# Routed-expert tail: per-parity completion semaphores and table-driven waits for the accumulating output DMAs

A Trainium2 kernel in raw Bass, reviewed for correctness before it was run.

## The reference

~~~python
import numpy as np
import jax
import jax.numpy as jnp
def _softmax(x, axis=-1):
    return jax.nn.softmax(x, axis=axis)
def _gelu(x):
    return jax.nn.gelu(x, approximate=True)
def _silu(x):
    return jax.nn.silu(x)
def _sigmoid(x):
    return jax.nn.sigmoid(x)
def _layernorm(x, axis=-1, eps=1e-05):
    m = jnp.mean(x, axis=axis, keepdims=True)
    v = jnp.var(x, axis=axis, keepdims=True)
    return (x - m) / jnp.sqrt(v + eps)
def _scatter_add(tgt, idx, src, axis=0):
    return tgt.at[idx].add(src)
def _segment_sum(src, seg, n):
    return jax.ops.segment_sum(src, seg, n)
kernel_name = 'mk_seq_preln_d1_jaxref_r4_48b1ac'
def setup_inputs(seed: int=0):
    np.random.seed(seed)
    _w = jnp.asarray
    def _L0_attn_setup():
        import jax, jax.numpy as jnp
        import numpy as np
        B, N, D, H = (4, 1024, 256, 16)
        HD = D // H
        MLP = 4 * D
        def _ln(x, w, b):
            m = x.mean(-1, keepdims=True)
            v = x.var(-1, keepdims=True)
            return (x - m) / jnp.sqrt(v + 1e-05) * w + b
        key = jax.random.key(seed)
        ks = jax.random.split(key, 12)
        s = 1.0 / np.sqrt(D)
        sm = 1.0 / np.sqrt(MLP)
        return {'q_x': jax.random.normal(ks[0], (B, N, D), jnp.float32), 'ln1_w': jnp.ones((D,), jnp.float32), 'ln1_b': jnp.zeros((D,), jnp.float32), 'wq': jax.random.normal(ks[1], (D, D), jnp.float32) * s, 'bq': jnp.zeros((D,), jnp.float32), 'wk': jax.random.normal(ks[2], (D, D), jnp.float32) * s, 'bk': jnp.zeros((D,), jnp.float32), 'wv': jax.random.normal(ks[3], (D, D), jnp.float32) * s, 'bv': jnp.zeros((D,), jnp.float32), 'wo': jax.random.normal(ks[4], (D, D), jnp.float32) * s, 'bo': jnp.zeros((D,), jnp.float32), 'ln2_w': jnp.ones((D,), jnp.float32), 'ln2_b': jnp.zeros((D,), jnp.float32), 'fc_w': jax.random.normal(ks[5], (D, MLP), jnp.float32) * s, 'fc_b': jnp.zeros((MLP,), jnp.float32), 'proj_w': jax.random.normal(ks[6], (MLP, D), jnp.float32) * sm, 'proj_b': jnp.zeros((D,), jnp.float32)}
    _L0_attn_in = _L0_attn_setup()
    def _L0_ffn_setup():
        import jax, jax.numpy as jnp
        import numpy as np
        B, T, D = (4, 1024, 256)
        E = 8
        TOP_K = 2
        FFN = 768
        HALF = FFN // 2
        def _kaiming_uniform(key, shape, fan_in):
            bound = 1.0 / np.sqrt(fan_in)
            return jax.random.uniform(key, shape, jnp.float32, -bound, bound)
        key = jax.random.key(seed)
        ks = jax.random.split(key, 7)
        x = jax.random.normal(ks[0], (B, T, D), jnp.float32)
        gate_w = _kaiming_uniform(ks[1], (E, D), D) * 0.01
        w_up = _kaiming_uniform(ks[2], (E, FFN, D), D)
        w_down = _kaiming_uniform(ks[3], (E, D, HALF), HALF)
        sg_gate = _kaiming_uniform(ks[4], (HALF, D), D)
        sg_up = _kaiming_uniform(ks[5], (HALF, D), D)
        sg_down = _kaiming_uniform(ks[6], (D, HALF), HALF)
        return {'x': x, 'gate_w': gate_w, 'w_up': w_up, 'w_down': w_down, 'sg_gate': sg_gate, 'sg_up': sg_up, 'sg_down': sg_down}
    _L0_ffn_in = _L0_ffn_setup()
    _d = {'L0_attn_q_x': _L0_attn_in['q_x'], 'L0_attn_ln1_w': _L0_attn_in['ln1_w'], 'L0_attn_ln1_b': _L0_attn_in['ln1_b'], 'L0_attn_wq': _L0_attn_in['wq'], 'L0_attn_bq': _L0_attn_in['bq'], 'L0_attn_wk': _L0_attn_in['wk'], 'L0_attn_bk': _L0_attn_in['bk'], 'L0_attn_wv': _L0_attn_in['wv'], 'L0_attn_bv': _L0_attn_in['bv'], 'L0_attn_wo': _L0_attn_in['wo'], 'L0_attn_bo': _L0_attn_in['bo'], 'L0_attn_ln2_w': _L0_attn_in['ln2_w'], 'L0_attn_ln2_b': _L0_attn_in['ln2_b'], 'L0_attn_fc_w': _L0_attn_in['fc_w'], 'L0_attn_fc_b': _L0_attn_in['fc_b'], 'L0_attn_proj_w': _L0_attn_in['proj_w'], 'L0_attn_proj_b': _L0_attn_in['proj_b'], 'L0_ffn_gate_w': _L0_ffn_in['gate_w'], 'L0_ffn_w_up': _L0_ffn_in['w_up'], 'L0_ffn_w_down': _L0_ffn_in['w_down'], 'L0_ffn_sg_gate': _L0_ffn_in['sg_gate'], 'L0_ffn_sg_up': _L0_ffn_in['sg_up'], 'L0_ffn_sg_down': _L0_ffn_in['sg_down']}
    _x0 = _d['L0_attn_q_x']
    _d['L0_attn_q_x'] = jax.random.normal(jax.random.fold_in(jax.random.key(seed), 1), (16, 512, 256), dtype=_x0.dtype)
    del _x0
    return _d
def reference(L0_attn_q_x, L0_attn_ln1_w, L0_attn_ln1_b, L0_attn_wq, L0_attn_bq, L0_attn_wk, L0_attn_bk, L0_attn_wv, L0_attn_bv, L0_attn_wo, L0_attn_bo, L0_attn_ln2_w, L0_attn_ln2_b, L0_attn_fc_w, L0_attn_fc_b, L0_attn_proj_w, L0_attn_proj_b, L0_ffn_gate_w, L0_ffn_w_up, L0_ffn_w_down, L0_ffn_sg_gate, L0_ffn_sg_up, L0_ffn_sg_down):
    def _L0_attn_ref(q_x, ln1_w, ln1_b, wq, bq, wk, bk, wv, bv, wo, bo, ln2_w, ln2_b, fc_w, fc_b, proj_w, proj_b):
        import jax, jax.numpy as jnp
        import numpy as np
        B, N, D, H = (4, 1024, 256, 16)
        HD = D // H
        MLP = 4 * D
        def _ln(x, w, b):
            m = x.mean(-1, keepdims=True)
            v = x.var(-1, keepdims=True)
            return (x - m) / jnp.sqrt(v + 1e-05) * w + b
        b, n, c = q_x.shape
        xn = _ln(q_x, ln1_w, ln1_b)
        q = (xn @ wq + bq).reshape(b, n, H, HD).transpose(0, 2, 1, 3)
        k = (xn @ wk + bk).reshape(b, n, H, HD).transpose(0, 2, 1, 3)
        v = (xn @ wv + bv).reshape(b, n, H, HD).transpose(0, 2, 1, 3)
        fq = jax.nn.elu(q) + 1.0
        fk = jax.nn.elu(k) + 1.0
        kv = jnp.einsum('bhnd,bhne->bnde', fk, v)
        qkv = jnp.einsum('bhnd,bnde->bhne', fq, kv)
        k_sum = fk.sum(axis=1)
        qk = jnp.einsum('bhnd,bnd->bhn', fq, k_sum)
        attn = qkv / (qk[..., None] + 1e-06)
        attn = attn.transpose(0, 2, 1, 3).reshape(b, n, c)
        attn = attn @ wo + bo
        x = q_x + attn
        h = _ln(x, ln2_w, ln2_b)
        h = jax.nn.gelu(h @ fc_w + fc_b, approximate=False)
        return x + (h @ proj_w + proj_b)
    def _L0_ffn_ref(x, gate_w, w_up, w_down, sg_gate, sg_up, sg_down):
        import jax, jax.numpy as jnp
        import numpy as np
        B, T, D = (4, 1024, 256)
        E = 8
        TOP_K = 2
        FFN = 768
        HALF = FFN // 2
        def _kaiming_uniform(key, shape, fan_in):
            bound = 1.0 / np.sqrt(fan_in)
            return jax.random.uniform(key, shape, jnp.float32, -bound, bound)
        b, t, d = x.shape
        xf = x.reshape(b * t, d)
        N = xf.shape[0]
        logits = xf @ gate_w.T
        topk_logits, topk_idx = jax.lax.top_k(logits, TOP_K)
        topk_w = jax.nn.softmax(topk_logits.astype(jnp.float32), axis=-1).astype(x.dtype)
        comb = jnp.zeros((N, E), x.dtype).at[jnp.arange(N)[:, None], topk_idx].add(topk_w)
        wg = w_up[:, :HALF, :]
        wu = w_up[:, HALF:, :]
        out = jnp.zeros_like(xf)
        for e in range(E):
            g = xf @ wg[e].T
            u = xf @ wu[e].T
            y = jax.nn.silu(g) * u @ w_down[e].T
            out = out + comb[:, e:e + 1] * y
        shared = jax.nn.silu(xf @ sg_gate.T) * (xf @ sg_up.T) @ sg_down.T
        return (shared + out).reshape(b, t, d)
    x = L0_attn_q_x
    x = x + _L0_attn_ref(_layernorm(x, axis=-1), L0_attn_ln1_w, L0_attn_ln1_b, L0_attn_wq, L0_attn_bq, L0_attn_wk, L0_attn_bk, L0_attn_wv, L0_attn_bv, L0_attn_wo, L0_attn_bo, L0_attn_ln2_w, L0_attn_ln2_b, L0_attn_fc_w, L0_attn_fc_b, L0_attn_proj_w, L0_attn_proj_b)
    x = x + _L0_ffn_ref(_layernorm(x, axis=-1), L0_ffn_gate_w, L0_ffn_w_up, L0_ffn_w_down, L0_ffn_sg_gate, L0_ffn_sg_up, L0_ffn_sg_down)
    return x
_drawn_inputs = setup_inputs
def setup_inputs(seed=0):
    import zlib
    import numpy as np
    out = dict(_drawn_inputs(seed))
    spreads = {'L0_attn_ln1_w': (1.0, 0.2),
     'L0_attn_ln1_b': (0.0, 0.652),
     'L0_attn_bq': (0.0, 0.8),
     'L0_attn_bk': (0.0, 0.8),
     'L0_attn_bv': (0.0, 0.565),
     'L0_attn_bo': (0.0, 0.1),
     'L0_attn_ln2_w': (1.0, 0.2),
     'L0_attn_ln2_b': (0.0, 0.1),
     'L0_attn_fc_b': (0.0, 0.1),
     'L0_attn_proj_b': (0.0, 0.1)}
    factors = {'L0_attn_wq': 3.189}
    for name, (base, spread) in spreads.items():
        noise = np.random.default_rng([zlib.crc32(name.encode()), seed]).standard_normal(out[name].shape)
        drawn = base * np.exp(spread * noise) if base else spread * noise
        out[name] = jnp.asarray(drawn.astype(out[name].dtype))
    for name, factor in factors.items():
        out[name] = (out[name] * factor).astype(out[name].dtype)
    return out
~~~

## The kernel before

This version passed the check below.

Parts that the change does not touch are left out, as marked.

~~~python
from contextlib import ExitStack
import concourse.bass as bass
from concourse import mybir
FP32 = mybir.dt.float32
BF16 = mybir.dt.bfloat16
INT32 = mybir.dt.int32
UINT32 = mybir.dt.uint32
ALU = mybir.AluOpType
ACT = mybir.ActivationFunctionType
AX = mybir.AxisListType
P = 128
TOKENS = 16 * 512
D = 256
KC = D // P
HEADS = 16
HD = D // HEADS
MLP = 4 * D
FCH = MLP // P
EXPERTS = 8
HALF = 384
HCH = HALF // P
TPB = 4
BLOCK = TPB * P
BLOCKS = TOKENS // BLOCK
EPS = 1e-5
REGION = TOKENS + P
SORTED_TILES = 2 * TOKENS // P + EXPERTS - 1
SPARE_TILES = EXPERTS
ROW = D + 4
C_TOK, C_W0, C_W1, C_E0 = D, D + 1, D + 2, D + 3
EXW = KC * 2 * HALF + HCH * D
POOL_TILE = 3
DVE_HEADS = 12
POOL_HEADS = HEADS - DVE_HEADS
ORDER = (POOL_TILE, 0, 1, 2)
POOL_STEPS, DVE_STEPS = 23, 82
HE = HD + 1
def build(nc, x, wqkv, b_tok, ln1w, ln1b, ln2w, ln2b, wo, fc_w, fc_b, proj_w, gate_w, sg_up, sg_down,
          experts, out):
    ctx = ExitStack()
    with ctx:
        def sb(name, shape, dt=FP32):
            return ctx.enter_context(nc.sbuf_tensor(name, shape, dt))
        def sem(name):
            return ctx.enter_context(nc.semaphore(name))
        x_blk = x.rearrange("(b t p) d -> b p t d", t=TPB, p=P)
        out_blk = out[0:TOKENS, :].rearrange("(b t p) d -> b p t d", t=TPB, p=P)
        rows_sorted = nc.dram_tensor("rows_sorted", [EXPERTS * REGION + SPARE_TILES * P, ROW], FP32,
# ... lines 49 to 70 left out
        fqk_pool = sb("fqk_pool", [P, 2, HEADS, HD])
        prod = sb("prod", [P, HEADS * HE * HD])
        prod_pool = sb("prod_pool", [P, HEADS * HE * HD])
        qkv = [sb(f"qkv{j}", [P, HEADS, HE]) for j in range(2)]
# ... lines 75 to 108 left out
        slot_w = sb("slot_w", [P, 2, TPB, EXPERTS])
        slot = sb("slot", [P, 2 * TPB], INT32)
        tok = sb("tok", [P, TPB])
        pad_row = sb("pad_row", [P, ROW])
        pad_at = sb("pad_at", [P, EXPERTS], INT32)
        iota_p = sb("iota_p", [P, 1])
        def carver(buffer):
            used = [0]
            def piece(n):
                used[0] += n
                assert used[0] <= buffer.shape[1]
                return buffer[:, used[0] - n:used[0]]
            return piece
        piece, piece_pool = carver(prod), carver(prod_pool)
        xg = [piece(ROW) for _ in range(2)]
        xgT = [piece(D) for _ in range(2)]
        hg = piece(HALF)
        hact = piece(HALF)
        hgT = [piece(HALF) for _ in range(2)]
        tab_e = piece(SORTED_TILES)
        tab_ei = piece(SORTED_TILES).bitcast(INT32)
        tab_row = piece(SORTED_TILES).bitcast(INT32)
        tiles_f = piece(EXPERTS)
        tiles_to = piece(EXPERTS)
        cnt_i = piece(EXPERTS).bitcast(INT32)
        w_row = [piece(1) for _ in range(2)]
        tok_i = [piece(1).bitcast(INT32) for _ in range(2)]
        w_tmp = piece(2)
        meta = piece(ROW - D)
        yg = [piece_pool(D) for _ in range(2)]
        tab_first = piece_pool(SORTED_TILES)
        iota_k = piece_pool(SORTED_TILES)
        bias_hi = prod_pool[:, 0:5 * D // 2].bitcast(BF16)
        def bank(name):
            return ctx.enter_context(nc.psum_tensor(name, [P, 512], FP32))
        p_xT, p_q0, p_q1, p_core, p_b0, p_b1, p_b2, p_b3 = (
            bank(n) for n in ("p_xT", "p_q0", "p_q1", "p_core", "p_b0", "p_b1", "p_b2", "p_b3"))
        shared_bank = (p_b0, p_b2, p_b3)
        LOGITS, RANKS = 0, 2 * TPB * EXPERTS
        gate_bank, up_bank, y_bank = (p_q0, p_b0), (p_q1, p_b1), (p_b2, p_b3)
        weights_in = [sem(f"weights_in{j}") for j in range(3)]
        experts_in = sem("experts_in")
        pool_const = sem("pool_const")
        const_ready = sem("const_ready")
        tmp_ready = sem("tmp_ready")
        bias_ready = sem("bias_ready")
        xin_loaded = sem("xin_loaded")
        ln1_var = sem("ln1_var")
        ln1_std = sem("ln1_std")
        ln1_scale = sem("ln1_scale")
        xhat_ready = sem("xhat_ready")
        scale_ready = sem("scale_ready")
        xT_psum = sem("xT_psum")
        xnT_ready = sem("xnT_ready")
        qkv_psum = sem("qkv_psum")
        qkv_taken = sem("qkv_taken")
        feat_ready = sem("feat_ready")
# ... lines 166 to 201 left out
        shared_h = sem("shared_h")
        down_psum = sem("down_psum")
        out_ready = sem("out_ready")
        out_stored = sem("out_stored")
        dve_done = sem("dve_done")
        pool_done = sem("pool_done")
        init_stored = sem("init_stored")
        pads_at = sem("pads_at")
        pads_stored = sem("pads_stored")
        waits_passed = sem("waits_passed")
        tables_ready = sem("tables_ready")
        xg_loaded = [sem(f"xg_loaded{j}") for j in range(2)]
        xg_meta = sem("xg_meta")
        w_ready = sem("w_ready")
        gT_psum = sem("gT_psum")
        gT_ready = sem("gT_ready")
        gate_psum = sem("gate_psum")
        gu_psum = sem("gu_psum")
        g_act = sem("g_act")
        hg_ready = sem("hg_ready")
        hgT_psum = sem("hgT_psum")
        hgT_ready = sem("hgT_ready")
        y_psum = sem("y_psum")
        y_ready = sem("y_ready")
        added = sem("added")
        def wait(eng, s, value):
            if not isinstance(value, int) or value > 0:
                eng.wait_ge(s, value)
        def stand_alone(eng):
            eng.sem_inc(waits_passed, 1)
        class Chain:
            def __init__(self, eng, s):
                self.eng, self.s, self.base, self.n = eng, s, 0, 0
            def __call__(self, ins):
                self.later(ins)
                self.sync()
            def later(self, ins):
                self.n += 1
                ins.then_inc(self.s, 1)
                return self.n
            def reached(self, n):
                self.eng.wait_ge(self.s, self.base + n)
            def sync(self):
                self.eng.wait_ge(self.s, self.base + self.n)
            def enter(self, done, per_round):
                self.before, self.per_round = self.base + self.n, per_round
                self.base, self.n = self.before + done * per_round, 0
            def leave(self, rounds):
                assert self.n == self.per_round, f"{self.n} steps in a round"
                self.base, self.n = self.before + rounds * self.per_round, 0
        def announce(eng, ins, s, value):
            ins.then_inc(s, 1)
            eng.wait_ge(s, value)
        FIRST, LAST = 3, BLOCKS
        block = ctx.enter_context(nc.Block())
        @block.sync
        def _(sp):
            sp.dma_start(xin[:], x_blk[0]).then_inc(xin_loaded, 16)
            for dst, src in ((wqkv_sb, wqkv), (ln_sb[:, 0, :], ln1w), (ln_sb[:, 1, :], ln1b),
                             (ln_sb[:, 2, :], ln2w), (ln_sb[:, 3, :], ln2b), (fcb_sb, fc_b)):
                sp.dma_start(dst[:] if dst in (wqkv_sb, fcb_sb) else dst, src).then_inc(weights_in[0], 16)
            sp.dma_start(prod[:, 0:5 * D], b_tok.to_broadcast([P, 5 * D])).then_inc(weights_in[0], 16)
            for dst, src in ((wo_sb, wo), (fc_sb, fc_w), (proj_sb, proj_w)):
                sp.dma_start(dst[:], src).then_inc(weights_in[1], 16)
# ... lines 266 to 272 left out
            def body(c, core, stage_b, tail):
                if stage_b:
                    wait(sp, x1_read, c - 1)
                    sp.dma_start(xres[:], x_blk[bass.ds(c - 1, 1)].rearrange("b p t d -> p (b t) d")
                                 ).then_inc(xres_loaded, 16)
                if core and (not isinstance(c, int) or c < BLOCKS - 1):
                    wait(sp, xT_psum, 4 * (c + 1))
                    sp.dma_start(xin[:], x_blk[bass.ds(c + 1, 1)].rearrange("b p t d -> p (b t) d")
                                 ).then_inc(xin_loaded, 16)
                if isinstance(c, int) and c in (1, 2):
                    for e in range((c - 1) * EXPERTS // 2, c * EXPERTS // 2):
                        sp.dma_start(exp_sb[:, e, :], experts[e]).then_inc(experts_in, 16)
                if tail:
                    wait(sp, out_ready, c - 1)
                    sp.dma_start(out_blk[bass.ds(c - 2, 1)].rearrange("b p t d -> p (b t) d"), x1[:]
                                 ).then_inc(out_stored, 16)
            for c in range(FIRST):
                body(c, True, c >= 1, c >= 2)
            with sp.Fori(FIRST, LAST - 1) as c:
                body(c, True, True, True)
            body(BLOCKS - 1, True, True, True)
            body(BLOCKS, False, True, True)
            sp.wait_ge(pads_at, 1)
            for e in range(EXPERTS):
                row = sp.value_load(pad_at[0:1, e:e + 1], min_val=0, max_val=EXPERTS * REGION - P)
                sp.dma_start(rows_sorted[bass.ds(row, P), :], pad_row[:]).then_inc(pads_stored, 16)
            sp.wait_ge(tables_ready, 1)
            sp.wait_ge(init_stored, 32)
            sp.wait_ge(pads_stored, 16 * EXPERTS)
            sp.wait_ge(scattered, 16 * 2 * TPB * BLOCKS)
            def load(k, j):
                row = sp.value_load(tab_row[0:1, bass.ds(k, 1)], min_val=0,
                                    max_val=EXPERTS * REGION + (SPARE_TILES - 1) * P)
                wait(sp, gT_psum, k - 1)
                wait(sp, xg_meta, k - 1)
                sp.dma_start(xg[j], rows_sorted[bass.ds(row, P), :]).then_inc(xg_loaded[j], 16)
            load(0, 0)
            load(1, 1)
            body(BLOCKS + 1, False, False, True)
            with sp.Fori(1, SORTED_TILES // 2) as m:
                load(2 * m, 0)
                load(2 * m + 1, 1)
            load(SORTED_TILES - 1, 0)
            sp.wait_ge(out_stored, 16 * BLOCKS)
            sp.wait_ge(added, 16 * SORTED_TILES)
        @block.gpsimd
        def _(pool):
            g = nc.gpsimd
            done = Chain(pool, pool_done)
            done(g.memset(ident[:], 0.0))
            g.affine_select(out=ident[:], in_=ident[:], compare_op=ALU.not_equal, fill=1.0, base=0,
                            pattern=[[-1, P]], channel_multiplier=1).then_inc(pool_const, 1)
            done(g.memset(ones_bf[:], 1.0))
            g.affine_select(out=before_bf[:], in_=ones_bf[:], compare_op=ALU.is_gt, fill=0.0, base=0,
                            pattern=[[1, P]], channel_multiplier=-1).then_inc(pool_const, 1)
            done(g.memset(v_pool[:], 1.0))
            g.iota(iota_e[:], [[1, EXPERTS]], base=0, channel_multiplier=0,
                   allow_small_or_imprecise_dtypes=True).then_inc(pool_const, 1)
            g.iota(iota_r[:], [[REGION, EXPERTS]], base=0, channel_multiplier=0,
                   allow_small_or_imprecise_dtypes=True).then_inc(pool_const, 1)
            g.iota(tok[:], [[P, TPB]], base=-BLOCK, channel_multiplier=1,
                   allow_small_or_imprecise_dtypes=True).then_inc(pool_const, 1)
            g.iota(iota_p[:], [[0, 1]], base=0, channel_multiplier=1,
                   allow_small_or_imprecise_dtypes=True).then_inc(pool_const, 1)
            def halve_once(at, w, n):
                done(g.tensor_tensor(prod_pool[:, at:at + n * w], prod_pool[:, at:at + n * w],
                                     prod_pool[:, at + n * w:at + 2 * n * w], ALU.add))
            def halve(dst, at=0, first=8):
                w = dst.shape[-1]
# ... lines 342 to 346 left out
            def heads(c, u):
                wait(pool, share_ready, 3 * c + u)
                n = HD * POOL_HEADS * HE
                at = HEADS * HE * HD // 2
                done(g.tensor_tensor(
# ... lines 352 to 354 left out
                    kvT_pool[:].rearrange("p e d -> p d e").unsqueeze(2)
                    .to_broadcast([P, HD, POOL_HEADS, HE]), ALU.mult))
                announce(pool, halve(qkv[u % 2][:, DVE_HEADS:, :].rearrange("p h e -> p (h e)"), at),
                         share_done, 3 * c + u)
            def scatter(c):
                wait(pool, slots_ready, c - 1)
                stand_alone(pool)
                done.later(g.tensor_scalar(tok[:], tok[:], float(BLOCK), None, ALU.add))
                done(g.tensor_copy(rows[:, :, C_E0], first2[:, 0, :]))
                stand_alone(pool)
                done(g.tensor_copy(rows[:, :, C_TOK], tok[:]))
                stand_alone(pool)
                for s in range(2):
                    for t in range(TPB):
                        pool.indirect_dma_start(
                            out=rows_sorted[:, :],
                            out_offset=bass.IndirectOffsetOnAxis(
                                ap=slot[:, s * TPB + t:s * TPB + t + 1], axis=0),
                            in_=rows[:, t, :], in_offset=None).then_inc(scattered, 16)
            def gate_shared(c):
                wait(pool, up_taken, 2 * HCH * (c - 1))
                announce(pool, g.tensor_tensor(sg_g, sg_g, sg_u, ALU.mult), shared_h, c - 1)
            def body(c, core, stage_b, tail):
                if tail and (core or stage_b):
                    gate_shared(c)
                if core:
                    wait(pool, feat_ready, 4 * c + 1)
                    done(g.tensor_tensor(
                        prod_pool[:].rearrange("p (h d e) -> p h d e", h=HEADS, d=HD),
                        fqk_pool[:, 1].unsqueeze(3).to_broadcast([P, HEADS, HD, HE]),
                        v_pool[:].unsqueeze(2).to_broadcast([P, HEADS, HD, HE]), ALU.mult))
                    halve_once(0, HD * HE, 8)
                    heads(c, 1)
                    announce(pool, halve(kv_pool[:].rearrange("p d e -> p (d e)"), first=4), pool_v_used, c + 1)
                if tail:
                    scatter(c)
                if stage_b:
                    wait(pool, xres_loaded, 16 * c)
                    wait(pool, ln2_var, c)
                    announce(pool, g.tensor_tensor(xres[:], xres[:], xmid[:], ALU.add), xsum_ready, c)
                if core:
                    heads(c, 2)
                    done(g.tensor_tensor(
                        prod_pool[:].rearrange("p (d h e) -> p d h e", d=HD, h=HEADS),
                        fqk_pool[:, 0].rearrange("p h d -> p d h").unsqueeze(3)
                        .to_broadcast([P, HD, HEADS, HE]),
                        kv_pool[:].unsqueeze(2).to_broadcast([P, HD, HEADS, HE]), ALU.mult))
                    announce(pool, halve(qkv_pool[:].rearrange("p h e -> p (h e)")), pool_qkv, c + 1)
                    heads(c, 3)
            for c in range(FIRST):
                body(c, True, c >= 1, c >= 2)
            with pool.Fori(FIRST, LAST) as c:
                done.enter(c - FIRST, POOL_STEPS)
                body(c, True, True, True)
                done.leave(LAST - FIRST)
            body(BLOCKS, False, True, True)
            g.iota(iota_k, [[1, SORTED_TILES]], base=0, channel_multiplier=0,
                   allow_small_or_imprecise_dtypes=True).then_inc(pool_const, 1)
            body(BLOCKS + 1, False, False, True)
            pool.wait_ge(out_stored, 16 * BLOCKS)
            pool.wait_ge(init_stored, 32)
            def add(k, j):
                pool.wait_ge(y_ready, k + 1)
                wait(pool, added, 16 * k)
                stand_alone(pool)
                pool.indirect_dma_start(out=out[:, :],
                                        out_offset=bass.IndirectOffsetOnAxis(ap=tok_i[j], axis=0),
                                        in_=yg[j], in_offset=None, compute_op=ALU.add).then_inc(added, 16)
            add(0, 0)
            add(1, 1)
            with pool.Fori(1, SORTED_TILES // 2) as m:
                add(2 * m, 0)
                add(2 * m + 1, 1)
            add(SORTED_TILES - 1, 0)
        @block.scalar
        def _(act):
            a = nc.scalar
            def take_x(c, u):
                n = 4 * c + u
                wait(act, xT_psum, n + 1)
                wait(act, qkv_psum, n - 1)
                for k in range(KC):
                    ins = a.activation(xnT[u % 2][:, k, :], p_xT[:, k * P:(k + 1) * P], ACT.Identity,
                                       bias=ln_sb[:, 1, k:k + 1], scale=ln_sb[:, 0, k:k + 1])
                ins.then_inc(xnT_ready, 1)
            def take_qkv(c, u):
                n = 4 * c + u
                wait(act, qkv_psum, n + 1)
                wait(act, feat_ready, n)
                a.activation(eqk[:], p_q0[:], ACT.Exp)
                a.activation(rqk[:], p_q0[:], ACT.Relu)
                v = p_q1[:, 0:D].rearrange("p (h e) -> p h e", h=HEADS)
                if u == 0:
                    wait(act, pool_v_used, c)
                    ins = a.activation(v_pool[:, :, 0:HD], v, ACT.Copy)
                else:
                    ins = a.activation(v_dve[u % 2][:].rearrange("p e h -> p h e"), v, ACT.Copy)
                ins.then_inc(qkv_taken, 1)
# ... lines 453 to 470 left out
            def body(c, core, stage_b, tail):
                more = core and (not isinstance(c, int) or c < BLOCKS - 1)
                if core:
                    take_x(c, 2)
# ... lines 475 to 527 left out
                if stage_b:
# ... lines 529 to 531 left out
                    take_shared(c, range(3, 2 * HCH))
            act.wait_ge(pool_const, 3)
            act.wait_ge(tmp_ready, 1)
            wait(act, ln1_var, 1)
            a.activation(sq_a[:], sq_a[:], ACT.Sqrt).then_inc(ln1_std, 1)
            norm_1(0)
            act.wait_ge(weights_in[0], 16 * 7)
            take_x(0, 0)
            take_x(0, 1)
            take_qkv(0, 0)
            take_qkv(0, 1)
            for c in range(FIRST):
                body(c, True, c >= 1, c >= 2)
            with act.Fori(FIRST, LAST - 1) as c:
                body(c, True, True, True)
            body(BLOCKS - 1, True, True, True)
            body(BLOCKS, False, True, True)
            def take_gT(k, j):
                act.wait_ge(gT_psum, k + 1)
                wait(act, gu_psum, k - 1)
                a.activation(xgT[j], p_xT[:, 0:D], ACT.Copy).then_inc(gT_ready, 1)
            def silu(k, j):
                act.wait_ge(gate_psum, k + 1)
                wait(act, hg_ready, k)
                a.activation(hact, gate_bank[j][:, 0:HALF], ACT.Silu).then_inc(g_act, 1)
            def weigh(k, j):
                act.wait_ge(y_psum, k + 1)
                wait(act, w_ready, k + 1)
                wait(act, added, 16 * (k - 1))
                a.activation(yg[j], y_bank[j][:, 0:D], ACT.Copy, scale=w_row[j]).then_inc(y_ready, 1)
            act.wait_ge(tables_ready, 1)
            take_gT(0, 0)
            silu(0, 0)
            take_gT(1, 1)
            def pair(k, j):
                silu(k, j)
                take_gT(k + 1, 1 - j)
                weigh(k - 1, 1 - j)
            pair(1, 1)
            pair(2, 0)
            with act.Fori(1, (SORTED_TILES - 3) // 2) as m:
                pair(2 * m + 1, 1)
                pair(2 * m + 2, 0)
            pair(SORTED_TILES - 2, 1)
            silu(SORTED_TILES - 1, 0)
            weigh(SORTED_TILES - 2, 1)
            weigh(SORTED_TILES - 1, 0)
        @block.vector
        def _(dve):
            v = nc.vector
            done = Chain(dve, dve_done)
            def stats(src, mv):
                for t in range(TPB):
# ... lines 585 to 592 left out
            def ln1_stats(b):
                wait(dve, xin_loaded, 16 * (b + 1))
                stats(lambda t: xin[:, t, :], mv_a)
                done.later(v.tensor_scalar(sq_a[:, 0, :], mv_a[:, :, 1], 1.0, EPS, ALU.mult, ALU.add))
                v.tensor_scalar(sq_a[:, 1, :], mv_a[:, :, 1], 1.0 + EPS, EPS * EPS,
                                              ALU.mult, ALU.add).then_inc(ln1_var, 1)
            def ln1_scales(b):
                wait(dve, ln1_std, b + 1)
                done(v.reciprocal(rs_a[:, 0:2], sq_a[:]))
                v.scalar_tensor_tensor(rs_a[:, 2, :], mv_a[:, :, 0], -1.0, rs_a[:, 1, :],
                                                     ALU.mult, ALU.mult).then_inc(ln1_scale, 1)
            def scales_b(std, scale, c):
                wait(dve, std, c)
                done(v.reciprocal(rs_b[:, 0], sq_b[:]))
                v.scalar_tensor_tensor(rs_b[:, 1, :], mv_b[:, :, 0], -1.0, rs_b[:, 0, :],
                                                     ALU.mult, ALU.mult).then_inc(scale, 1)
            def keep_scales(c):
                wait(dve, a_ready, TPB * c)
                done.later(v.tensor_copy(a_scale[:, 0, :], rs_a[:, 0, :]))
                v.scalar_tensor_tensor(a_scale[:, 1, :], mv_a[:, :, 0], -1.0, rs_a[:, 0, :],
                                                     ALU.mult, ALU.mult).then_inc(scale_ready, 1)
            def features(c, u):
                n = 4 * c + u
                wait(dve, qkv_taken, n + 1)
                if u == 0:
                    ins = v.scalar_tensor_tensor(fqk_pool[:].rearrange("p a h d -> p (a h d)"), eqk[:], 1.0,
                                                 rqk[:], ALU.min, ALU.add)
                else:
                    done.later(v.scalar_tensor_tensor(fq[u % 2][:].rearrange("p h d -> p (h d)"), eqk[:, 0:D], 1.0,
                                                      rqk[:, 0:D], ALU.min, ALU.add))
# ... lines 623 to 631 left out
            def kv_products(u):
                done.later(v.tensor_reduce(kvT[:, HD, :], fkT, AX.X, ALU.add))
                done.later(v.tensor_tensor(
                    prod[:, 0:HD * HD * HEADS].rearrange("p (e d h) -> p e d h", e=HD, d=HD),
                    fkT.unsqueeze(1).to_broadcast([P, HD, HD, HEADS]),
                    v_dve[u % 2][:].unsqueeze(2).to_broadcast([P, HD, HD, HEADS]), ALU.mult))
            def kv_sums(half):
                n = HD * HD // 2
                done.later(v.tensor_reduce(
                    p_core[:, kv_first + half * n:kv_first + (half + 1) * n],
                    prod[:, half * n * HEADS:(half + 1) * n * HEADS].rearrange("p (a h) -> p a h", h=HEADS),
                    AX.X, ALU.add))
            def share(c, u):
                done.sync()
                v.tensor_copy(kvT_pool[:], kvT).then_inc(share_ready, 1)
            def q_products(u):
                done.sync()
                n = DVE_HEADS
                done.later(v.tensor_tensor(
                    prod[:, 0:n * HE * HD].rearrange("p (h e d) -> p h e d", h=n, e=HE),
                    fq[u % 2][:, 0:n].unsqueeze(2).to_broadcast([P, n, HE, HD]),
                    kvT.unsqueeze(1).to_broadcast([P, n, HE, HD]), ALU.mult))
# ... lines 654 to 679 left out
            def residual_1(c):
# ... lines 681 to 687 left out
                stats(lambda t: xmid[:, t, :], mv_b)
                v.tensor_scalar(sq_b[:], mv_b[:, :, 1], 1.0, EPS, ALU.mult, ALU.add).then_inc(ln2_var, 1)
            def residual_2(c):
                wait(dve, xsum_ready, c)
# ... lines 692 to 699 left out
                averages(mv_b)
                v.tensor_scalar(sq_b[:], mv_b[:, :, 1], 1.0, EPS, ALU.mult, ALU.add).then_inc(x1_read, 1)
            def choose(c):
                wait(dve, logits_psum, c)
# ... lines 704 to 738 left out
            def weights(c):
                wait(dve, gap_exp, c)
                done(v.tensor_scalar(gap[:], gap_e[:], 1.0, None, ALU.add))
                done(v.reciprocal(rows[:, :, C_W0], gap[:]))
                v.tensor_tensor(rows[:, :, C_W1], gap_e[:], rows[:, :, C_W0], ALU.mult).then_inc(slots_ready, 1)
            def finish(c):
                wait(dve, down_psum, c - 1)
# ... lines 746 to 748 left out
            def body(c, core, stage_b, tail):
# ... lines 750 to 803 left out
                if stage_b:
                    place(c)
                    weights(c)
            dve.wait_ge(pool_const, 4)
            ln1_stats(0)
            announce(dve, v.memset(act_tmp[:], 0.0), tmp_ready, 1)
            ln1_scales(0)
            dve.wait_ge(weights_in[0], 16 * 7)
            dve.wait_ge(pool_const, 6)
            done(v.memset(bias_bf[:], 0.0))
            for lo, hi in ((0, 3 * D), (3 * D, 5 * D)):
                left, part, high = prod[:, lo:hi], prod[:, 5 * D + lo:5 * D + hi], bias_hi[:, lo:hi]
                for row in (0, 32, 64):
                    ins = v.tensor_copy(bias_bf[row:row + 1, lo:hi], left[row:row + 1, :])
# ... lines 818 to 822 left out
                if lo == 0:
                    announce(dve, ins, bias_ready, 1)
                else:
                    done(ins)
            done(v.tensor_copy(free_row[:], iota_r[:]))
            done(v.memset(pad_row[:, D:ROW], 0.0))
            done(v.tensor_scalar(pad_row[:, C_TOK:C_TOK + 1], iota_p[:], float(TOKENS), None, ALU.add))
            v.memset(pad_row[:, 0:D], 0.0).then_inc(const_ready, 1)
            features(0, 0)
            for c in range(FIRST):
                body(c, True, c >= 1, c >= 2)
            with dve.Fori(FIRST, LAST - 1) as c:
                done.enter(c - FIRST, DVE_STEPS)
                body(c, True, True, True)
                done.leave(LAST - 1 - FIRST)
            body(BLOCKS - 1, True, True, True)
            body(BLOCKS, False, True, True)
            announce(dve, v.tensor_scalar(pad_at[:], free_row[:], iota_p[:, 0:1], None, ALU.add), pads_at, 1)
            done(v.tensor_tensor(tiles_f, free_row[:], iota_r[:], ALU.subtract))
            done(v.tensor_scalar(cnt_i, tiles_f, float(P - 1), None, ALU.add))
            done(v.tensor_scalar(cnt_i, cnt_i, P.bit_length() - 1, None, ALU.arith_shift_right))
            done(v.tensor_copy(tiles_f, cnt_i))
            done(v.tensor_copy(tiles_to, tiles_f))
            for e in range(1, EXPERTS):
                done(v.tensor_tensor(tiles_to[:, e:e + 1], tiles_to[:, e:e + 1], tiles_to[:, e - 1:e], ALU.add))
            over = prod[:, 0:SORTED_TILES * EXPERTS].rearrange("p (k e) -> p k e", e=EXPERTS)
            wide = [P, SORTED_TILES, EXPERTS]
            dve.wait_ge(pool_const, 7)
            done(v.tensor_tensor(over, iota_k.unsqueeze(2).to_broadcast(wide),
                                 tiles_to.unsqueeze(1).to_broadcast(wide), ALU.is_ge))
            done(v.tensor_reduce(tab_e, over, AX.X, ALU.add))
            done(v.tensor_scalar(tab_ei, tab_e, float(EXPERTS - 1), None, ALU.min))
            done(v.tensor_tensor(over, over, tiles_f.unsqueeze(1).to_broadcast(wide), ALU.mult))
            done(v.tensor_reduce(tab_first, over, AX.X, ALU.add))
            done(v.tensor_tensor(tab_first, iota_k, tab_first, ALU.subtract))
            done(v.tensor_scalar(tab_first, tab_first, float(P), None, ALU.mult))
            v.scalar_tensor_tensor(tab_row, tab_e, float(REGION), tab_first, ALU.mult, ALU.add
                                   ).then_inc(tables_ready, 1)
            wait(dve, up_taken, 2 * HCH * BLOCKS)
            announce(dve, v.tensor_tensor(sg_g, sg_g, sg_u, ALU.mult), shared_h, BLOCKS)
            body(BLOCKS + 1, False, False, True)
            def keep_meta(k, j):
                dve.wait_ge(xg_loaded[j], 16 * (k // 2 + 1) if isinstance(k, int) else 8 * (k - j) + 16)
                announce(dve, v.tensor_copy(meta, xg[j][:, D:ROW]), xg_meta, k + 1)
            def meta_weights(k, j):
                wait(dve, added, 16 * (k - 1))
                tok_c, w0, w1, e0 = (meta[:, i - D:i - D + 1] for i in (C_TOK, C_W0, C_W1, C_E0))
                done.later(v.tensor_copy(tok_i[j], tok_c))
                done(v.tensor_tensor(w_tmp[:, 0:1], e0, tab_e[:, bass.ds(k, 1)], ALU.is_equal))
                done(v.scalar_tensor_tensor(w_tmp[:, 1:2], w_tmp[:, 0:1], 0.0, w1, ALU.is_equal, ALU.mult))
                announce(dve, v.scalar_tensor_tensor(w_row[j], w0, w_tmp[:, 0:1], w_tmp[:, 1:2],
                                                     ALU.mult, ALU.add), w_ready, k + 1)
            def gated(k, j):
                dve.wait_ge(g_act, k + 1)
                dve.wait_ge(gu_psum, k + 1)
                wait(dve, hgT_psum, k)
                announce(dve, v.tensor_tensor(hg, hact, up_bank[j][:, 0:HALF], ALU.mult), hg_ready, k + 1)
            def take_hT(k, j):
                dve.wait_ge(hgT_psum, k + 1)
                wait(dve, y_psum, k - 1)
                announce(dve, v.tensor_copy(hgT[j], p_core[:, 0:HALF]), hgT_ready, k + 1)
            def tile(k, j):
                keep_meta(k, j)
                gated(k, j)
                take_hT(k, j)
                meta_weights(k, j)
            tile(0, 0)
            tile(1, 1)
            with dve.Fori(1, SORTED_TILES // 2) as m:
                done.enter(m - 1, 6)
                tile(2 * m, 0)
                tile(2 * m + 1, 1)
                done.leave(SORTED_TILES // 2 - 1)
            tile(SORTED_TILES - 1, 0)
        @block.tensor
        def _(pe):
            t_ = nc.tensor
            def project_x(c, u, part):
                n = 4 * c + u
                if part == "T":
# ... lines 903 to 907 left out
                    ins.then_inc(xT_psum, 1)
                else:
                    wait(pe, xnT_ready, n + 1)
                    wait(pe, qkv_taken, n)
                    parts = ((p_q0, 0, 512), (p_q1, 512, 768))
                    for bnk, lo, hi in parts:
                        for k in range(KC):
                            t_.matmul(bnk[:, 0:hi - lo], xnT[u % 2][:, k, :], wqkv_sb[:, k, lo:hi],
                                      start=k == 0, stop=False)
                    if isinstance(n, int) and n == 0:
                        pe.wait_ge(bias_ready, 1)
                    for bnk, lo, hi in parts:
                        ins = t_.matmul(bnk[:, 0:hi - lo], ones_bf[:], bias_bf[:, lo:hi],
                                        start=False, stop=True)
                    ins.then_inc(qkv_psum, 1)
            def transpose_block(src, banks, ready, tile_ready=None):
                for t in range(TPB):
                    if tile_ready:
                        tile_ready(t)
                    for k, bnk in enumerate(banks):
                        ins = t_.transpose(bnk[:, t * P:(t + 1) * P], src[:, t, k * P:(k + 1) * P], ident[:])
                        if t == TPB - 1:
                            ins.then_inc(ready, 1)
            def to_tokens(src, chunks, w, banks, bias_at, ready, at_last_chunk=None, between=None,
                          per_bank=False):
                for t in range(TPB):
# ... lines 934 to 936 left out
                    for k in range(chunks):
                        if t == 0 and k == chunks - 1 and at_last_chunk:
                            at_last_chunk()
                        ins = t_.matmul(o, src[:, k, t * P:(t + 1) * P], w[:, k, :], start=k == 0,
                                        stop=bias_at is None and k == chunks - 1)
                    if bias_at is not None:
                        ins = t_.matmul(o, ones_bf[:], bias_bf[:, bias_at:bias_at + D], start=False, stop=True)
                    if t % 2 == 1 and (t == TPB - 1 or per_bank):
                        ins.then_inc(ready, 1)
            def body(c, core, stage_b, tail):
                more = core and (not isinstance(c, int) or c < BLOCKS - 1)
                if core:
                    project_x(c, 2, "T")
# ... lines 950 to 956 left out
                if stage_b:
                    if isinstance(c, int) and c == 1:
                        pe.wait_ge(const_ready, 1)
                        pe.wait_ge(weights_in[1], 16 * 3)
# ... lines 961 to 1021 left out
            def ranks(c):
# ... lines 1023 to 1029 left out
                ins.then_inc(ranks_psum, 1)
            pe.wait_ge(pool_const, 6)
            pe.wait_ge(weights_in[0], 16 * 7)
            project_x(0, 0, "T")
# ... lines 1034 to 1047 left out
            def gT(k, j):
                pe.wait_ge(xg_loaded[j], 16 * (k // 2 + 1) if isinstance(k, int) else 8 * (k - j) + 16)
                wait(pe, gT_ready, k)
                for c in range(KC):
# ... lines 1052 to 1068 left out
            def down(k, j, e):
# ... lines 1070 to 1075 left out
                ins.then_inc(y_psum, 1)
            pe.wait_ge(tables_ready, 1)
            pe.wait_ge(experts_in, 16 * EXPERTS)
            gT(0, 0)
# ... lines 1080 to 1099 left out
def kernel(**inputs):
# ... lines 1101 to 1131 left out
    for name, a in arrays.items():
        feeds[f"in_{name}"] = np.ascontiguousarray(a)
        args.append(nc.dram_tensor(f"in_{name}", list(a.shape), mybir.dt.from_np(a.dtype),
                                   kind="ExternalInput").ap())
    args.append(nc.dram_tensor("out_rows", [TOKENS + P, D], FP32, kind="ExternalOutput").ap())
# ... lines 1137 to 1140 left out
~~~

## The change

The routed-expert phase adds 135 sorted tiles into `out` with accumulating indirect DMAs, which used to run strictly one after another. The change lets the add of tile k run beside the add of tile k-1 when both tiles belong to the same expert, because an expert holds each token at most once and the two row sets are then disjoint. `added` is split into one semaphore per tile parity. A table, `tab_wait`, computed on the Vector engine beside `tab_row`, tells the Pool engine how far the other parity must have come before each add.

~~~diff
--- before.py
+++ after.py
@@ -137,8 +137,10 @@
         meta = piece(ROW - D)
         yg = [piece_pool(D) for _ in range(2)]
         tab_first = piece_pool(SORTED_TILES)
         iota_k = piece_pool(SORTED_TILES)
+        iota_w = piece_pool(SORTED_TILES + 1)
+        tab_wait = piece_pool(SORTED_TILES + 1).bitcast(INT32)
         bias_hi = prod_pool[:, 0:5 * D // 2].bitcast(BF16)
         def bank(name):
             return ctx.enter_context(nc.psum_tensor(name, [P, 512], FP32))
         p_xT, p_q0, p_q1, p_core, p_b0, p_b1, p_b2, p_b3 = (
@@ -222,9 +224,9 @@
         hgT_psum = sem("hgT_psum")
         hgT_ready = sem("hgT_ready")
         y_psum = sem("y_psum")
         y_ready = sem("y_ready")
-        added = sem("added")
+        added = [sem(f"added{j}") for j in range(2)]
         def wait(eng, s, value):
             if not isinstance(value, int) or value > 0:
                 eng.wait_ge(s, value)
         def stand_alone(eng):
@@ -313,9 +315,10 @@
                 load(2 * m, 0)
                 load(2 * m + 1, 1)
             load(SORTED_TILES - 1, 0)
             sp.wait_ge(out_stored, 16 * BLOCKS)
-            sp.wait_ge(added, 16 * SORTED_TILES)
+            for j in range(2):
+                sp.wait_ge(added[j], 16 * ((SORTED_TILES + 1 - j) // 2))
         @block.gpsimd
         def _(pool):
             g = nc.gpsimd
             done = Chain(pool, pool_done)
@@ -409,21 +412,32 @@
                 done.leave(LAST - FIRST)
             body(BLOCKS, False, True, True)
             g.iota(iota_k, [[1, SORTED_TILES]], base=0, channel_multiplier=0,
                    allow_small_or_imprecise_dtypes=True).then_inc(pool_const, 1)
+            g.iota(iota_w, [[16, (SORTED_TILES + 1) // 2], [16, 2]], base=0, channel_multiplier=0,
+                   allow_small_or_imprecise_dtypes=True).then_inc(pool_const, 1)
             body(BLOCKS + 1, False, False, True)
             pool.wait_ge(out_stored, 16 * BLOCKS)
             pool.wait_ge(init_stored, 32)
+            pool.wait_ge(tables_ready, 1)
             def add(k, j):
+                if isinstance(k, int):
+                    before = 16 * ((k + 1) // 2)
+                else:
+                    before = pool.value_load(tab_wait[0:1, bass.ds(k, 1)], min_val=16,
+                                             max_val=8 * (SORTED_TILES + 1))
                 pool.wait_ge(y_ready, k + 1)
-                wait(pool, added, 16 * k)
+                wait(pool, added[j], 16 * (k // 2) if isinstance(k, int) else 8 * (k - j))
+                wait(pool, added[1 - j], before)
                 stand_alone(pool)
                 pool.indirect_dma_start(out=out[:, :],
                                         out_offset=bass.IndirectOffsetOnAxis(ap=tok_i[j], axis=0),
-                                        in_=yg[j], in_offset=None, compute_op=ALU.add).then_inc(added, 16)
+                                        in_=yg[j], in_offset=None, compute_op=ALU.add).then_inc(added[j], 16)
             add(0, 0)
             add(1, 1)
-            with pool.Fori(1, SORTED_TILES // 2) as m:
+            add(2, 0)
+            add(3, 1)
+            with pool.Fori(2, SORTED_TILES // 2) as m:
                 add(2 * m, 0)
                 add(2 * m + 1, 1)
             add(SORTED_TILES - 1, 0)
         @block.scalar
@@ -556,9 +570,9 @@
                 a.activation(hact, gate_bank[j][:, 0:HALF], ACT.Silu).then_inc(g_act, 1)
             def weigh(k, j):
                 act.wait_ge(y_psum, k + 1)
                 wait(act, w_ready, k + 1)
-                wait(act, added, 16 * (k - 1))
+                wait(act, added[j], 16 * (k // 2) if isinstance(k, int) else 8 * (k - j))
                 a.activation(yg[j], y_bank[j][:, 0:D], ACT.Copy, scale=w_row[j]).then_inc(y_ready, 1)
             act.wait_ge(tables_ready, 1)
             take_gT(0, 0)
             silu(0, 0)
@@ -846,17 +860,23 @@
             for e in range(1, EXPERTS):
                 done(v.tensor_tensor(tiles_to[:, e:e + 1], tiles_to[:, e:e + 1], tiles_to[:, e - 1:e], ALU.add))
             over = prod[:, 0:SORTED_TILES * EXPERTS].rearrange("p (k e) -> p k e", e=EXPERTS)
             wide = [P, SORTED_TILES, EXPERTS]
-            dve.wait_ge(pool_const, 7)
+            dve.wait_ge(pool_const, 8)
             done(v.tensor_tensor(over, iota_k.unsqueeze(2).to_broadcast(wide),
                                  tiles_to.unsqueeze(1).to_broadcast(wide), ALU.is_ge))
             done(v.tensor_reduce(tab_e, over, AX.X, ALU.add))
             done(v.tensor_scalar(tab_ei, tab_e, float(EXPERTS - 1), None, ALU.min))
             done(v.tensor_tensor(over, over, tiles_f.unsqueeze(1).to_broadcast(wide), ALU.mult))
             done(v.tensor_reduce(tab_first, over, AX.X, ALU.add))
             done(v.tensor_tensor(tab_first, iota_k, tab_first, ALU.subtract))
             done(v.tensor_scalar(tab_first, tab_first, float(P), None, ALU.mult))
+            same = prod[:, SORTED_TILES * EXPERTS:SORTED_TILES * (EXPERTS + 1)]
+            done(v.memset(same[:, 0:1], 0.0))
+            done(v.tensor_tensor(same[:, 1:], tab_e[:, 1:], tab_e[:, :SORTED_TILES - 1], ALU.is_equal))
+            done(v.scalar_tensor_tensor(same, tab_e, float(EXPERTS), same, ALU.is_lt, ALU.mult))
+            done(v.scalar_tensor_tensor(tab_wait[:, 0:SORTED_TILES], same, -16.0, iota_w[:, 0:SORTED_TILES],
+                                        ALU.mult, ALU.add))
             v.scalar_tensor_tensor(tab_row, tab_e, float(REGION), tab_first, ALU.mult, ALU.add
                                    ).then_inc(tables_ready, 1)
             wait(dve, up_taken, 2 * HCH * BLOCKS)
             announce(dve, v.tensor_tensor(sg_g, sg_g, sg_u, ALU.mult), shared_h, BLOCKS)
@@ -864,9 +884,9 @@
             def keep_meta(k, j):
                 dve.wait_ge(xg_loaded[j], 16 * (k // 2 + 1) if isinstance(k, int) else 8 * (k - j) + 16)
                 announce(dve, v.tensor_copy(meta, xg[j][:, D:ROW]), xg_meta, k + 1)
             def meta_weights(k, j):
-                wait(dve, added, 16 * (k - 1))
+                wait(dve, added[j], 16 * (k // 2) if isinstance(k, int) else 8 * (k - j))
                 tok_c, w0, w1, e0 = (meta[:, i - D:i - D + 1] for i in (C_TOK, C_W0, C_W1, C_E0))
                 done.later(v.tensor_copy(tok_i[j], tok_c))
                 done(v.tensor_tensor(w_tmp[:, 0:1], e0, tab_e[:, bass.ds(k, 1)], ALU.is_equal))
                 done(v.scalar_tensor_tensor(w_tmp[:, 1:2], w_tmp[:, 0:1], 0.0, w1, ALU.is_equal, ALU.mult))
~~~

## The check

The check is the build for the chip, then a run in the instruction-level simulator with its race detector on. The run must end, and the outputs must be finite and agree with the reference within bounds. The ways it can end:

A. it passes
B. a data race: two accesses to the same memory (SBUF, PSUM or DRAM) that nothing orders, a PSUM bank conflict among them
C. a semaphore race: a wait that different increments can meet, or an increment or clear that is not ordered with a wait and can change what the wait sees
D. deadlock or hang: instructions wait on each other for ever, whether the build finds the cycle, the simulator stops, or the run times out
E. NaN or inf turns up in an output or on the way
F. wrong values: finite, but they differ from the reference by more than the check allows
G. a read of memory that was never written or still holds another tile's data, or an access out of bounds
H. the build refuses the kernel: no space, an operand or instruction that the hardware rules do not allow, or a check of the builder such as low-precision accumulation
I. the chip stops the program with an error

## The review, before the run

**DRAM rows of `out`.** This is the main risk.
- Add k waits for its own parity with `8 * (k - j)`, which is 16·(k//2), so k-2, k-4 and so on have landed.
- The full wait on the other parity is 16·((k+1)//2). `iota_w` gives 16a+16b at index 2a+b, which is exactly that.
- `same * -16` relaxes the wait by one DMA, so only k-1 may still be in flight.
- Tiles k-1 and k of one expert hold distinct tokens, because top-2 picks two different experts.
- Pad rows (`TOKENS + p`) occur only in an expert's last tile, once per p. The next expert's first tile takes the full wait.
- Spare tiles all name pad rows. They have `tab_e` = 8, and `is_lt` against `float(EXPERTS)` clears `same`, so they stay serial.
- Rows are 1024 bytes, so neighbouring rows share no bytes.
- The earlier version already keeps eight unordered scatters into `rows_sorted[:, :]` in flight. Overlapping indirect DMAs on disjoint rows therefore passed the detector before.

**Semaphore arithmetic.**
- Even tiles number 68 and odd tiles 67. The SP waits are 16·(136//2)=1088 and 16·(135//2)=1072, both exact.
- The Pool loop runs m=2..66, so k=4..133, and tiles 0–3 and 134 are unrolled.
- At k=4 the table holds 32 or 16, and at k=133 it holds at most 1072. Both lie inside `min_val=16` and 1088.
- k=2 could have given 0, but it is unrolled with a full wait of 16.
- The Trainium skill's page "DMA: Bandwidth & Descriptors" warns that two DMAs in flight on one semaphore make a partial count ambiguous. Here each add waits for its own parity's earlier adds, so each semaphore has at most one DMA in flight.
- The relaxed wait names a value that add k-1 already waited for. The in-flight increment cannot help meet it.

**Buffers used again.**
- `yg[j]` and `tok_i[j]` were last read by add k-2. `weigh` and `meta_weights` now wait on `added[j]` for exactly those adds.
- `w_row[j]` was last read by `weigh(k-2)`. Add k-2 follows it through `y_ready`.
- `w_tmp` and `meta` belong to the Vector engine alone.
- Nothing indexed by the other parity relied on the dropped wait.
- In the ACT loop, `pair(2m+1,1)` calls `weigh(2m,0)` with wait 16m, and `pair(2m+2,0)` calls `weigh(2m+1,1)` with wait 16m. Both are right.

**Tables.**
- `pool_const` reaches 6 at the start, 7 after `iota_k` and 8 after `iota_w`. `dve.wait_ge(pool_const, 8)` covers both.
- `tab_wait` is finished by `done(...)` before `tab_row` raises `tables_ready`. Pool now waits for `tables_ready` before its first load.
- That wait makes no cycle. `tables_ready` needs the `iota_w` that Pool issues before its last body, and the Vector engine raises it before its own last body.

**Space and aliasing.**
- `prod_pool` pieces end at 512+135+135+136+136=1054 of 4352 columns. `bias_hi` (columns 0–639) is a startup buffer.
- No core stage runs on Pool after the iotas, and its earlier products were waited for.
- `same` is `prod[:, 1080:1215]`. It lies behind `over` and inside `hg` (1032–1415).
- `hg` is first written by the Vector engine in `gated`, after the tables. `tab_e` starts at 2568, clear of both.

**Uninitialised reads and shapes.**
- `same[:, 0:1]` is set to zero, and the comparison covers the other 134 columns.
- The unwritten column 135 of `tab_wait` is never loaded.
- All values are small integers, exact in fp32 before conversion to int32.

**Step counts.** The Vector round still has 6 chained steps, and `POOL_STEPS` and `DVE_STEPS` are untouched. The new steps lie outside the counted rounds.

**Least trusted place.** `g.iota(iota_w, [[16, 68], [16, 2]])` fills a flat 136-column view from a two-level pattern, so a builder demanding equal shapes would object. The element counts agree. Next is a loaded register used as a wait value on Pool. Register-valued waits and `value_load` were each already in use.

Chances: A 87%, B 4%, C 2%, D 1%, E 0.5%, F 1.5%, G 1%, H 2.5%, I 0.5%.

Forecast: A.

## The result

The version passed the check. It also gave the right result on a Trainium2 chip.

## An earlier try

An earlier version of this change failed with a data race:

~~~text
RaceCondition: Single-core race (core 0)
READ(out_rows) without proper synchronization with prior op WRITE(out_rows) that updates added1 to 1056, but this READ only waited on added1 >= 1040. Both are SDMA packets (numbered per (queue, engine) ring, over the whole run, in the order their producers registered them): prior is packet #259 on SWDGE queue 0 (qPoolDynamic) engine 0; current is packet #260 on SWDGE queue 0 (qPoolDynamic) engine 0: same ring (engine 0), but no packet from #259 up to (not including) #260 carries DMB, and a bit on the later packet itself orders nothing before it. Remedy: DMB on the earlier packet (or one betwee [cut]
Prior Instruction I-900 :  PL DMACopy out=[dt.float32@out_rows_set:[[256, 8320], [1, 256]]] in=[dt.float32@prod_pool_set+256:[[4352, 128], [1, 256]], dt.int32@prod_set+3000:[[4352, 128], [1, 1]], R[Pool_last_index_898]] queue=qPoolDynamic mode=Copy oob_is_err=True cce_op=AluOpType.add single_packet=False ant_dge_precooked=False  update:S[added1]+=16
[cut]
~~~

From that version to this one:

~~~diff
--- before.py
+++ after.py
@@ -867,18 +867,19 @@
             done(v.tensor_reduce(tab_e, over, AX.X, ALU.add))
             done(v.tensor_scalar(tab_ei, tab_e, float(EXPERTS - 1), None, ALU.min))
             done(v.tensor_tensor(over, over, tiles_f.unsqueeze(1).to_broadcast(wide), ALU.mult))
             done(v.tensor_reduce(tab_first, over, AX.X, ALU.add))
             done(v.tensor_tensor(tab_first, iota_k, tab_first, ALU.subtract))
             done(v.tensor_scalar(tab_first, tab_first, float(P), None, ALU.mult))
             same = prod[:, SORTED_TILES * EXPERTS:SORTED_TILES * (EXPERTS + 1)]
             done(v.memset(same[:, 0:1], 0.0))
             done(v.tensor_tensor(same[:, 1:], tab_e[:, 1:], tab_e[:, :SORTED_TILES - 1], ALU.is_equal))
+            done(v.scalar_tensor_tensor(same, tab_e, float(EXPERTS), same, ALU.is_lt, ALU.mult))
             done(v.scalar_tensor_tensor(tab_wait[:, 0:SORTED_TILES], same, -16.0, iota_w[:, 0:SORTED_TILES],
                                         ALU.mult, ALU.add))
             v.scalar_tensor_tensor(tab_row, tab_e, float(REGION), tab_first, ALU.mult, ALU.add
                                    ).then_inc(tables_ready, 1)
             wait(dve, up_taken, 2 * HCH * BLOCKS)
             announce(dve, v.tensor_tensor(sg_g, sg_g, sg_u, ALU.mult), shared_h, BLOCKS)
             body(BLOCKS + 1, False, False, True)
             def keep_meta(k, j):
                 dve.wait_ge(xg_loaded[j], 16 * (k // 2 + 1) if isinstance(k, int) else 8 * (k - j) + 16)
~~~

## Why

The risky accesses are the accumulating DMAs into `out`: each reads and rewrites its rows, and two may now be in flight. Add k waits for its own parity with `8 * (k - j)`, which is 16·(k//2), so adds k-2, k-4 and so on have landed. For the other parity the full value is 16·((k+1)//2), and `iota_w` holds exactly that. A relaxed entry is 16 lower, so only add k-1 can still be running.

Two neighbours of one real expert touch different rows. The two chosen experts of a token differ, so a token appears at most once per expert. The pads start at the expert's count and hold `TOKENS + p` once per p, so those that a tile of the expert reads fall only in its last tile. The next expert's first tile fails `ALU.is_equal` and takes the full wait.

Spare tiles are where that argument stops. They all have `tab_e` equal to 8, so neighbours compare equal whether or not their rows are disjoint. The earlier try lacked only this line:

`done(v.scalar_tensor_tensor(same, tab_e, float(EXPERTS), same, ALU.is_lt, ALU.mult))`

It failed with a READ of `out_rows` that "only waited on added1 >= 1040" while the prior write raised it to 1056. 1056 is 16·66, the 66th odd add, which is tile 131; the message's source `prod_pool_set+256` is `yg[1]`. Tile 132 needs 16·(133//2) = 1056 and, relaxed, waits for 1040. The added line changes only entries with `tab_e` at 8 or above, and with it the check passes, so it settles that this pair was spare. The message also says that sharing a ring did not order the two packets. That spare tiles hold pad rows fits the report, but the code that fills them is left out.

The semaphores hold because each parity has its own, and an add first waits for the earlier adds of that parity. Each semaphore therefore has at most one DMA in flight. A relaxed wait names a value that add k-1 itself already waited for, so a partial increment of k-1 plays no part in meeting it. With one shared `added`, increments of two running DMAs could mix to meet a wait (not run).

`yg[j]` and `tok_i[j]` are protected by the same value: `weigh` and `meta_weights` wait on `added[j]` for `8 * (k - j)`, so add k-2 has finished reading before they are rewritten. Waiting on `added[1 - j]` there would guard the wrong buffer (not run).

The table reaches the Pool engine in order. `pool_const` reaches 8 after `iota_w`, and the Vector engine waits for 8. `tab_wait` is completed by `done(...)` before `tab_row` raises `tables_ready`, and `pool.wait_ge(tables_ready, 1)` comes before the first load. Pool issues the iota before its `body(BLOCKS + 1, ...)`, and the Vector engine raises `tables_ready` before its own, so no cycle forms.

The loop loads k = 4 to 133. Its smallest possible entry is 32 - 16 = 16 and its largest possible 1072, inside `min_val=16` and `max_val=8 * (SORTED_TILES + 1)` = 1088. The final waits, 1088 and 1072, match 68 even and 67 odd adds.

The evidence does not settle other routings, which would move the expert boundaries and the number of spare tiles. It says nothing of the time saved.

## On a chip

A simulator pass leaves open whether overlapping accumulates lose additions on silicon: the Trainium skill's "DMA: Bandwidth & Descriptors" says an accumulate reads its destination and writes it later, and another write to those bytes in between is lost. The code keeps overlapping adds on disjoint rows, and the chip run gave the right result, but it is one reported run and does not show how often two adds truly overlapped.

## The review in hindsight

The forecast was right. The deciding step was "They have `tab_e` = 8, and `is_lt` against `float(EXPERTS)` clears `same`, so they stay serial". The earlier try shows that without that line the check ends in a data race on the spare tiles. The count that the relaxed wait leaves only k-1 in flight, and that k-1 had already waited for the same value, closed the semaphore question too.

Two steps were weaker than they read. "Spare tiles all name pad rows" was stated as fact, though the code that fills those rows is left out. The safe conclusion did not need it, since those tiles take the full wait whatever rows they name.

"Overlapping indirect DMAs on disjoint rows therefore passed the detector before" rested on the scatters into `rows_sorted`, which are plain writes. The adds carry `compute_op=ALU.add` and also read their destination, so the precedent did not fully cover them; the argument from distinct tokens did.

## What to carry to other kernels

When a serial chain of accumulating DMAs is relaxed under a condition such as "same expert", list every class of tile that meets the condition, the padding and spare tiles included, and check that its rows are disjoint from those of every DMA that may run beside it. Issuing the DMAs on one queue does not replace that: the earlier try raced between two packets of the same ring. Where a wait counts only some of the DMAs that may be in flight, give each of them its own semaphore, since the Trainium skill's "DMA: Bandwidth & Descriptors" shows that a shared count can be met by partial increments, and then recompute every wait that guarded a reused buffer.
